# A change to a kernel

A Trainium2 kernel in raw Bass. Each change is traced through the code before it is run; then its result is given, and at the end why.

## The inputs

From the reference program:

~~~python
kernel_name = 'mk_dlrm_tower_d1_rec_r8_4334e6'
~~~

The reference program's inputs, by name, type and shape:

~~~text
dense_ctx: float32 [512, 16]
ids: int32 [512, 27]
tbl_0: float32 [125000, 128]
tbl_1: float32 [12500, 128]
tbl_2: float32 [12500, 128]
tbl_3: float32 [1250, 128]
tbl_4: float32 [12500, 128]
tbl_5: float32 [1000, 128]
tbl_6: float32 [12500, 128]
tbl_7: float32 [1250, 128]
tbl_8: float32 [1250, 128]
tbl_9: float32 [12500, 128]
tbl_10: float32 [1000, 128]
tbl_11: float32 [12500, 128]
tbl_12: float32 [1000, 128]
tbl_13: float32 [1250, 128]
tbl_14: float32 [12500, 128]
tbl_15: float32 [1250, 128]
tbl_16: float32 [1250, 128]
tbl_17: float32 [1250, 128]
tbl_18: float32 [1250, 128]
tbl_19: float32 [12500, 128]
tbl_20: float32 [1250, 128]
tbl_21: float32 [1250, 128]
tbl_22: float32 [1250, 128]
tbl_23: float32 [1000, 128]
tbl_24: float32 [1000, 128]
tbl_25: float32 [1000, 128]
tbl_26: float32 [1250, 128]
W_top1: float32 [367, 512]
b_top1: float32 [512]
W_top2: float32 [512, 256]
b_top2: float32 [256]
W_top3: float32 [256, 1]
~~~

## The kernel

This version passes the check below. Lines that stand in the diff are not repeated here, as marked.

~~~python
# ... lines 1 to 41 stand in the diff
            return ctx.enter_context(nc.sbuf_tensor(name, shape, dt))
        def pb(name, shape, dt=fp32):
            return ctx.enter_context(nc.psum_tensor(name, shape, dt))
        def sem(name):
            return ctx.enter_context(nc.semaphore(name))
        ids_sb = sb("ids_sb", [P, T, FG], i32)
        pick_ids = sb("pick_ids", [V, FP, B], i32)
        pick_half = sb("pick_half", [V, 2, B], fp16)
        row_int = sb("row_int", [V, 2, CM], i32)
        row_no = sb("row_no", [V, 2, CM])
        table = sb("table", [V, 2, CM, D])
        parts = sb("parts", [V, 2, 3, CM, D], bf16)
        hot = sb("hot", [V, 2, CM, B], bf16)
# ... lines 55 to 61 stand in the diff
        w3_sb = sb("w3_sb", [P, N2])
        b1_sb = sb("b1_sb", [P, N1])
        b2_sb = sb("b2_sb", [P, N2])
        h1 = sb("h1", [P, N1, P])
        h2 = sb("h2", [P, N2, P])
        y_sb = sb("y_sb", [1, B])
        psT = pb("psT", [P, 2, 4, P])
# ... lines 69 to 75 stand in the diff
        pad_zero = sem("pad_zero")
        w1_in = sem("w1_in")
        w2_in = sem("w2_in")
# ... lines 79 to 85 stand in the diff
        half_ready = sem("half_ready")
        hot_ready = sem("hot_ready")
        high_ready = sem("high_ready")
        rest_ready = sem("rest_ready")
# ... lines 90 to 103 stand in the diff
        h1_dve = sem("h1_dve")
        h1_act = sem("h1_act")
        h2_dve = sem("h2_dve")
# ... lines 107 to 144 stand in the diff
            sp.dma_start(ids_sb[:, :, :], ids.rearrange("(t p) f -> p t f", p=P)).then_inc(ids_in, 16)
            for k in range(FP):
# ... lines 147 to 171 stand in the diff
        @block.gpsimd
        def _(pool):
            pool.memset(ident[:, :], 0.0).then_inc(ident_zero, 1)
            pool.wait_ge(ident_zero, 1)
            pool.affine_select(out=ident[:, :], in_=ident[:, :], compare_op=ALU.not_equal, fill=1.0, base=0,
                               pattern=[[-1, P]], channel_multiplier=1).then_inc(ident_ready, 1)
            pool.iota(row_int[:, 0, :], pattern=[[1, CM]], base=0, channel_multiplier=min(CH)).then_inc(row_int_ready, 1)
            pool.iota(row_int[:, 1, :], pattern=[[1, CM]], base=0, channel_multiplier=max(CH)).then_inc(row_int_ready, 1)
# ... lines 180 to 249 stand in the diff
                    for k in range(N1):
# ... lines 251 to 256 stand in the diff
                    last = pe.matmul(psY, w3_sb[:, k:k + 1], h2[:, k, :], start=k == 0, stop=k == N2 - 1)
# ... lines 258 to 286 stand in the diff
                last.then_inc(hot_ready, 1)
            def split_rest(k):
                whole = table[:, k % 2, 0:CH[k], :]
                dve.wait_ge(high_ready, k + 1)
                dve.tensor_tensor(whole, whole, parts[:, k % 2, 0, 0:CH[k], :], ALU.subtract).then_inc(rest_ready, 1)
            def split_low(k):
# ... lines 293 to 389 stand in the diff
    from concourse.bass_utils import run_bass_kernel_spmd
# ... lines 391 to 417 stand in the diff
~~~

## The check

Each version is built for the chip and then run in the instruction-level simulator with its race detector on. The run must end, and the outputs must be finite and agree with the reference within bounds. A version can fail by a data race, a semaphore race, a deadlock, NaN or inf, wrong values, a read of memory that it has not written, or a refusal by the build. The simulator fills memory that was never written with NaN and refuses most reads of bytes that still belong to an earlier tile.

## Change 1, to the kernel above

~~~diff
--- before.py
+++ after.py
@@ -1,41 +1,42 @@
 import concourse.bass as bass
 from concourse import mybir
 from contextlib import ExitStack
-def dlrm_tower(nc, dense_rows, ids, picked_ids, tables, w1_rows, b1_cols, w2, b2_cols, w3_cols, out):
+def dlrm_tower(nc, dense_rows, ids, picked_ids, gathered_tables, picked_tables,
+               w1_chunks, b1_cols, w2, b2_cols, w3_cols, out):
     fp32 = mybir.dt.float32
+    bf16 = mybir.dt.bfloat16
+    fp16 = mybir.dt.float16
+    i32 = mybir.dt.int32
     ALU = mybir.AluOpType
     ACT = mybir.ActivationFunctionType
     P = 128
-    bf16 = mybir.dt.bfloat16
-    fp16 = mybir.dt.float16
-    i32 = mybir.dt.int32
     B, FG = ids.shape
     FP = picked_ids.shape[0]
     F = FG + FP
-    D = tables[0].shape[1]
+    D = gathered_tables[0].shape[1]
     T = B // P
     S = 4
     G = P // S
     Q = 32
-    SF = S * F
-    QUADS = [list(range(f, min(f + 4, FG))) for f in range(0, FG, 4)]
+    PLACE = list(range(FG - LATE)) + list(range(F - LATE, F))
+    ODD = (FG - LATE) % 4
+    QUADS = ([list(range(ODD))] if ODD else []) + [list(range(f, f + 4)) for f in range(ODD, FG, 4)]
     NQ = len(QUADS)
-    V = 125
-    CH = [tables[f].shape[0] // V for f in range(FG, F)]
-    CM = max(CH)
+    PICK_AT = FG - LATE
     GB = 4
     GU = 2 * GB
     U = G // GU
-    K = (F - 1) // 2
-    J = F + K
-    I = 9
-    NC = F // I
-    PAIRS = I * K
+    J = F - 1
+    W = (J - LATE) // 2
     DN = dense_rows.shape[0]
-    DENSE = [(0, P - PAIRS), (P - PAIRS, DN), (DN, DN)]
-    ROWS = [PAIRS + b - a for a, b in DENSE]
+    BLOCK_ROWS = [W * W, W * W, W * W, J * LATE]
+    ROWS = BLOCK_ROWS[:3] + [BLOCK_ROWS[3] + DN]
+    NC = len(ROWS)
     N1 = w2.shape[0] // P
     N2 = w2.shape[1] // P
+    V = 125
+    CH = [t.shape[0] // V for t in picked_tables]
+    CM = max(CH)
     ctx = ExitStack()
     with ctx:
         def sb(name, shape, dt=fp32):
@@ -55,7 +56,7 @@
         ident = sb("ident", [P, P])
         rows = sb("rows", [P, 2, FG, D])
         ET = sb("ET", [P, T, G, S, Q])
-        gram = sb("gram", [P, 2, F, G])
+        gram = sb("gram", [P, 2, J, G])
         zT = sb("zT", [P, T, NC, P])
         w1_sb = sb("w1_sb", [P, NC, N1 * P])
         w2_sb = sb("w2_sb", [P, N1, N2 * P])
@@ -69,7 +70,11 @@
         psG = pb("psG", [P, 2, 2, 512])
         psH = pb("psH", [P, 2, 4, P])
         psY = psH[0:1, 0, 3, :]
-        scratch = nc.dram_tensor("pairs_scratch", (T, P, J, G), fp32, kind="Internal").ap()
+        def h1_psum(t, n):
+            return psG[:, n // 2, n % 2, 0:P] if t == T - 1 else psH[:, n // 2, n % 2, :]
+        psP = psG[:, :, 0, :]
+        early = nc.dram_tensor("early_pairs", (T, 2, P, W * G), fp32, kind="Internal").ap()
+        late = nc.dram_tensor("late_pairs", (T, P, LATE * G), fp32, kind="Internal").ap()
         ids_in = sem("ids_in")
         ident_zero = sem("ident_zero")
         ident_ready = sem("ident_ready")
@@ -79,7 +84,7 @@
         small_in = sem("small_in")
         dense_in = sem("dense_in")
         gathered = [[sem(f"gathered_{t}_{q}") for q in range(NQ)] for t in range(T)]
-        pick_ids_in = sem("pick_ids_in")
+        pick_ids_in = [sem(f"pick_ids_in_{k}") for k in range(FP)]
         row_int_ready = sem("row_int_ready")
         row_no_ready = sem("row_no_ready")
         table_in = [sem(f"table_in_{k}") for k in range(FP)]
@@ -90,14 +95,17 @@
         middle_ready = sem("middle_ready")
         low_ready = sem("low_ready")
         filled = sem("filled")
+        picked = sem("picked")
+        picked_out = sem("picked_out")
         et_dve = sem("et_dve")
         et_act = sem("et_act")
         multiplied = sem("multiplied")
         gram_dve = sem("gram_dve")
         gram_act = sem("gram_act")
-        scratch_in = [sem(f"scratch_in_{t}") for t in range(T)]
-        z_in = [sem(f"z_in_{t}") for t in range(T)]
-        z_last_in = sem("z_last_in")
+        early_out = [sem(f"early_out_{t}") for t in range(T)]
+        late_out = [sem(f"late_out_{t}") for t in range(T)]
+        early_in = [sem(f"early_in_{t}") for t in range(T)]
+        late_in = [sem(f"late_in_{t}") for t in range(T)]
         l1_done = sem("l1_done")
         l2_done = sem("l2_done")
         l3_done = sem("l3_done")
@@ -107,38 +115,32 @@
         h2_act = sem("h2_act")
         y_ready = sem("y_ready")
         out_done = sem("out_done")
-        fills = []
-        for q in range(max(FP, NQ)):
-            fills += [("pick", k, None) for k in range(q, min(q + 1, FP))]
-            fills += [("quad", 0, x) for x in range(q, min(q + 1, NQ))]
-        FIRST = len(fills)
-        fills += [("quad", t, q) for t in range(1, T) for q in range(NQ)]
-        BY_DVE = [n >= FIRST and n % 2 == 0 for n in range(len(fills))]
+        BY_DVE = [n >= NQ and n % 2 == 0 for n in range(T * NQ)]
         def wait_copied(eng, n):
             if sum(BY_DVE[:n]):
                 eng.wait_ge(et_dve, sum(BY_DVE[:n]))
             if n - sum(BY_DVE[:n]):
                 eng.wait_ge(et_act, n - sum(BY_DVE[:n]))
-        def ring_views(n):
-            kind, t, q = fills[n]
-            if kind == "pick":
-                return (ET[:, :, :, :, FG + t],
-                        psT[:, n % 2, :, :].rearrange("d t (s g) -> d t g s", s=S))
-            fs = QUADS[q]
-            return (ET[:, t, :, :, fs[0]:fs[-1] + 1],
+        def quad_views(n):
+            fs = QUADS[n % NQ]
+            at = PLACE[fs[0]]
+            return (ET[:, n // NQ, :, :, at:at + len(fs)],
                     psT[:, n % 2, 0:len(fs), :].rearrange("d f (s g) -> d g s f", s=S))
-        def gram_view(t, u, s):
-            m = t * U + u
-            src = psG[Q * s:Q * (s + 1), m % 2, :, 0:GB * SF].rearrange(
-                "i b (g c) -> i b g c", c=SF)[:, :, :, F * s:F * (s + 1)]
-            dst = gram[Q * s:Q * (s + 1), t % 2, :, GU * u:GU * (u + 1)].rearrange(
-                "i j (b g) -> i b g j", b=2)
+        def units_of(t):
+            blocks = [(0, J)] if t < T - 1 else [(0, J - LATE)]
+            units = [(t, GU * u, GU, GB, a, b) for a, b in blocks for u in range(U)]
+            if t == T - 1:
+                units += [(t, G // 2 * h, G // 2, G // 2, J - LATE, J) for h in range(2)]
+            return units
+        UNITS = [u for t in range(T) for u in units_of(t)]
+        EARLY_UNITS = len(UNITS) - 2
+        def unit_views(m, s):
+            t, g, n, per_bank, a, b = UNITS[m]
+            w = b - a
+            src = psG[Q * s:Q * (s + 1), m % 2, 0:n // per_bank, 0:per_bank * S * w].rearrange(
+                "i b (g c) -> i b g c", c=S * w)[:, :, :, w * s:w * (s + 1)]
+            dst = gram[Q * s:Q * (s + 1), t % 2, a:b, g:g + n].rearrange("i j (b g) -> i b g j", g=per_bank)
             return dst, src
-        def read_pairs(eng, t, c, landed):
-            for s in range(S):
-                first = scratch[t, Q * s + I * c, I * c + 1:I * c + 2, :]
-                src = bass.AP(first.tensor, first.offset, [[(J + 1) * G, I], [G, K], [1, G]])
-                eng.dma_start(zT[0:PAIRS, t, c, G * s:G * (s + 1)], src).then_inc(landed, 16)
         block = ctx.enter_context(nc.Block())
         @block.sync
         def _(sp):
@@ -147,25 +149,48 @@
                 if k >= 2:
                     sp.wait_ge(low_ready, k - 1)
                 sp.dma_start(table[:, k % 2, 0:CH[k], :],
-                             tables[FG + k].rearrange("(p c) d -> p c d", c=CH[k])).then_inc(table_in[k], 16)
-            for c in range(NC):
-                sp.dma_start(w1_sb[0:ROWS[c], c, :], w1_rows[sum(ROWS[:c]):sum(ROWS[:c + 1]), :]).then_inc(w1_in, 16)
-            for c, (a, b) in enumerate(DENSE):
-                if b > a:
-                    sp.dma_start(zT[PAIRS:PAIRS + b - a, :, c, :],
-                                 dense_rows[a:b, :].rearrange("k (t p) -> k t p", p=P)).then_inc(dense_in, 16)
+                             picked_tables[k].rearrange("(p c) d -> p c d", c=CH[k])).then_inc(table_in[k], 16)
+            sp.dma_start(w1_sb[:, :, :], w1_chunks).then_inc(w1_in, 16)
+            sp.dma_start(zT[BLOCK_ROWS[3]:ROWS[3], :, 3, :],
+                         dense_rows.rearrange("k (t p) -> k t p", p=P)).then_inc(dense_in, 16)
             sp.dma_start(w2_sb[:, :, :], w2.rearrange("(k p) n -> p k n", p=P)).then_inc(w2_in, 16)
             sp.dma_start(b1_sb[:, :], b1_cols).then_inc(small_in, 16)
             sp.dma_start(b2_sb[:, :], b2_cols).then_inc(small_in, 16)
             sp.dma_start(w3_sb[:, :], w3_cols).then_inc(small_in, 16)
-            for t in range(T):
+            def write_early(t):
+                sp.dma_start(early[t].rearrange("b p c -> p b c"),
+                             gram[:, t % 2, 0:2 * W, :].rearrange("p (b j) g -> p b (j g)", b=2)
+                             ).then_inc(early_out[t], 16)
+            def write_late(t):
+                sp.dma_start(late[t], gram[:, t % 2, 2 * W:J, :].rearrange("p j g -> p (j g)")
+                             ).then_inc(late_out[t], 16)
+            def read_rows(t, c, block, i0, ni, w, landed):
+                src = block.rearrange("(s i) (j g) -> s i j g", s=S, g=G)[:, i0:i0 + ni, :, :].rearrange(
+                    "s i j g -> (i j) s g")
+                sp.dma_start(zT[0:ni * w, t, c, :].rearrange("r (s g) -> r s g", s=S), src).then_inc(landed, 16)
+            def read_early(t):
+                sp.wait_ge(early_out[t], 16)
+                read_rows(t, 0, early[t, 0], 0, W, W, early_in[t])
+                read_rows(t, 1, early[t, 1], 0, W, W, early_in[t])
+                read_rows(t, 2, early[t, 1], W, W, W, early_in[t])
+            def read_late(t):
+                sp.wait_ge(late_out[t], 16)
+                read_rows(t, 3, late[t], 0, J, LATE, late_in[t])
+            for t in range(T - 1):
                 sp.wait_ge(gram_dve, U * (t + 1))
                 sp.wait_ge(gram_act, U * (t + 1))
-                sp.dma_start(scratch[t, :, 0:F, :], gram[:, t % 2, :, :]).then_inc(scratch_in[t], 16)
-                sp.dma_start(scratch[t, :, F:J, :], gram[:, t % 2, 0:K, :]).then_inc(scratch_in[t], 16)
-                sp.wait_ge(scratch_in[t], 32)
-                for c in range(NC - 1 if t == T - 1 else NC):
-                    read_pairs(sp, t, c, z_in[t])
+                write_early(t)
+                write_late(t)
+                read_early(t)
+                read_late(t)
+            sp.wait_ge(gram_dve, EARLY_UNITS)
+            sp.wait_ge(gram_act, EARLY_UNITS)
+            write_early(T - 1)
+            read_early(T - 1)
+            sp.wait_ge(gram_dve, len(UNITS))
+            sp.wait_ge(gram_act, len(UNITS))
+            write_late(T - 1)
+            read_late(T - 1)
             sp.wait_ge(y_ready, T)
             sp.dma_start(out.rearrange("b o -> o b"), y_sb[:, :]).then_inc(out_done, 16)
             sp.wait_ge(out_done, 16)
@@ -180,70 +205,79 @@
             pool.wait_ge(ids_in, 16)
             for t in range(T):
                 if t >= 2:
-                    pool.wait_ge(filled, fills.index(("quad", t - 2, NQ - 1)) + 1)
+                    pool.wait_ge(filled, NQ * (t - 1))
                 for q in range(NQ):
                     for f in QUADS[q]:
                         pool.indirect_dma_start(
-                            out=rows[:, t % 2, f, :], out_offset=None, in_=tables[f],
+                            out=rows[:, t % 2, f, :], out_offset=None, in_=gathered_tables[f],
                             in_offset=bass.IndirectOffsetOnAxis(ap=ids_sb[:, t, f:f + 1], axis=0),
                         ).then_inc(gathered[t][q], 16)
-            pool.wait_ge(scratch_in[T - 1], 32)
-            read_pairs(pool, T - 1, NC - 1, z_last_in)
         @block.tensor
         def _(pe):
             def transposes(n):
-                _, t, q = fills[n]
+                t, q = divmod(n, NQ)
                 pe.wait_ge(gathered[t][q], 16 * len(QUADS[q]))
                 if n >= 2:
                     wait_copied(pe, n - 1)
                 for x, f in enumerate(QUADS[q]):
                     last = pe.transpose(psT[:, n % 2, x, :], rows[:, t % 2, f, :], ident[:, :])
                 last.then_inc(filled, 1)
-            def pick(n):
-                k = fills[n][1]
-                if n >= 2:
-                    wait_copied(pe, n - 1)
+            def pick(k):
+                if k >= 2:
+                    pe.wait_ge(picked_out, k - 1)
                 pe.wait_ge(hot_ready, k + 1)
                 for x, ready in enumerate((high_ready, middle_ready, low_ready)):
                     pe.wait_ge(ready, k + 1)
                     for c in range(CH[k]):
-                        last = pe.matmul(psT[:, n % 2, :, :].rearrange("d t p -> d (t p)"),
-                                         parts[:, k % 2, x, c, :], hot[:, k % 2, c, :],
+                        last = pe.matmul(psP[:, k % 2, :], parts[:, k % 2, x, c, :], hot[:, k % 2, c, :],
                                          start=x == 0 and c == 0, stop=x == 2 and c == CH[k] - 1)
-                last.then_inc(filled, 1)
-            def products(t):
-                wait_copied(pe, FIRST + NQ * t)
-                for u in range(U):
-                    m = t * U + u
-                    if m >= 2:
-                        pe.wait_ge(gram_dve, m - 1)
-                        pe.wait_ge(gram_act, m - 1)
-                    for x in range(GU):
-                        group = ET[:, t, GU * u + x, :, :]
-                        o = psG[:, m % 2, x // GB, SF * (x % GB):SF * (x % GB + 1)]
-                        last = pe.matmul(o, group.rearrange("d s f -> d (s f)"), group[:, :, 0:F], start=True, stop=True)
-                    last.then_inc(multiplied, 1)
-            def mlp(t):
-                if t < T - 1:
-                    pe.wait_ge(z_in[t], 16 * NC * S)
-                else:
-                    pe.wait_ge(z_in[t], 16 * (NC - 1) * S)
-                    pe.wait_ge(z_last_in, 16 * S)
+                last.then_inc(picked, 1)
+            def product_unit(m):
+                t, g, n, per_bank, a, b = UNITS[m]
+                if m >= 2:
+                    pe.wait_ge(gram_dve, m - 1)
+                    pe.wait_ge(gram_act, m - 1)
+                w = S * (b - a)
+                for x in range(n):
+                    group = ET[:, t, g + x, :, :]
+                    o = psG[:, m % 2, x // per_bank, w * (x % per_bank):w * (x % per_bank + 1)]
+                    last = pe.matmul(o, group.rearrange("d s f -> d (s f)"), group[:, :, a + 1:b + 1],
+                                     start=True, stop=True)
+                last.then_inc(multiplied, 1)
+            def layer1(t):
+                last_tile = t == T - 1
+                pe.wait_ge(early_in[t], 48)
                 if t == 0:
-                    pe.wait_ge(w1_in, 16 * NC)
-                    pe.wait_ge(dense_in, 32)
+                    pe.wait_ge(w1_in, 16)
+                    pe.wait_ge(dense_in, 16)
+                elif last_tile:
+                    pe.wait_ge(gram_dve, len(UNITS))
+                    pe.wait_ge(gram_act, len(UNITS))
                 else:
                     pe.wait_ge(y_ready, t)
                     pe.wait_ge(h2_act, t)
-                for n in range(N1):
-                    for c in range(NC):
-                        last = pe.matmul(psH[:, n // 2, n % 2, :], w1_sb[0:ROWS[c], c, P * n:P * (n + 1)],
-                                         zT[0:ROWS[c], t, c, :], start=c == 0, stop=c == NC - 1)
-                    if n % 2 == 1:
-                        last.then_inc(l1_done, 1)
+                def chunk(n, c):
+                    return pe.matmul(h1_psum(t, n), w1_sb[0:ROWS[c], c, P * n:P * (n + 1)], zT[0:ROWS[c], t, c, :],
+                                     start=c == 0, stop=c == NC - 1)
+                if last_tile:
+                    for n in range(N1):
+                        for c in range(NC - 1):
+                            chunk(n, c)
+                    pe.wait_ge(late_in[t], 16)
+                    for n in range(N1):
+                        last = chunk(n, NC - 1)
+                        if n % 2 == 1:
+                            last.then_inc(l1_done, 1)
+                else:
+                    pe.wait_ge(late_in[t], 16)
+                    for n in range(N1):
+                        for c in range(NC):
+                            last = chunk(n, c)
+                        if n % 2 == 1:
+                            last.then_inc(l1_done, 1)
+            def layer2(t):
                 if t == 0:
                     pe.wait_ge(w2_in, 16)
-                    pe.wait_ge(small_in, 48)
                 pe.wait_ge(h1_dve, 2 * (t + 1))
                 pe.wait_ge(h1_act, 2 * (t + 1))
                 for n in range(N2):
@@ -251,6 +285,9 @@
                         last = pe.matmul(psH[:, n, 2, :], w2_sb[:, k, P * n:P * (n + 1)], h1[:, k, :],
                                          start=k == 0, stop=k == N1 - 1)
                     last.then_inc(l2_done, 1)
+            def layer3(t):
+                if t == 0:
+                    pe.wait_ge(small_in, 48)
                 pe.wait_ge(h2_dve, t + 1)
                 pe.wait_ge(h2_act, t + 1)
                 for k in range(N2):
@@ -258,29 +295,52 @@
                 last.then_inc(l3_done, 1)
             pe.wait_ge(ident_ready, 1)
             pe.wait_ge(pad_zero, 1)
-            for n in range(FIRST):
-                if fills[n][0] == "pick":
-                    pick(n)
+            for x in range(max(FP, NQ)):
+                if x < FP:
+                    pick(x)
+                if x < NQ:
+                    transposes(x)
+            wait_copied(pe, NQ)
+            pe.wait_ge(picked_out, FP)
+            for u in range(U):
+                product_unit(u)
+            for t in range(1, T):
+                last_tile = t == T - 1
+                for q in range(NQ - 1):
+                    transposes(NQ * t + q)
+                    if not last_tile:
+                        for at, layer in LAYER_AT:
+                            if at == q:
+                                (layer1, layer2, layer3)[layer](t - 1)
+                if not last_tile:
+                    transposes(NQ * (t + 1) - 1)
+                    wait_copied(pe, NQ * (t + 1))
+                    for u in range(U):
+                        product_unit(U * t + u)
                 else:
-                    transposes(n)
-            products(0)
-            for t in range(1, T):
-                for q in range(NQ):
-                    transposes(FIRST + NQ * (t - 1) + q)
-                products(t)
-                mlp(t - 1)
-            mlp(T - 1)
+                    wait_copied(pe, NQ * (t + 1) - 1)
+                    for m in range(U * t, EARLY_UNITS):
+                        product_unit(m)
+                    transposes(NQ * (t + 1) - 1)
+                    wait_copied(pe, NQ * (t + 1))
+                    for m in range(EARLY_UNITS, len(UNITS)):
+                        product_unit(m)
+                    for t_of in (t - 1, t):
+                        layer1(t_of)
+                        layer2(t_of)
+                        layer3(t_of)
         @block.vector
         def _(dve):
-            def ring_copy(n):
+            def quad_copy(n):
                 if BY_DVE[n]:
                     dve.wait_ge(filled, n + 1)
-                    dve.tensor_copy(*ring_views(n)).then_inc(et_dve, 1)
+                    dve.tensor_copy(*quad_views(n)).then_inc(et_dve, 1)
             def make_hot(k):
-                if k >= 2:
-                    dve.wait_ge(filled, fills.index(("pick", k - 2, None)) + 1)
+                dve.wait_ge(pick_ids_in[k], 16)
                 dve.tensor_copy(pick_half[:, k % 2, :], pick_ids[:, k, :]).then_inc(half_ready, 1)
                 dve.wait_ge(half_ready, k + 1)
+                if k >= 2:
+                    dve.wait_ge(picked, k - 1)
                 for c in range(CH[k]):
                     no = row_no[:, int(CH[k] != min(CH)), c:c + 1]
                     last = dve.tensor_scalar(hot[:, k % 2, c, :], pick_half[:, k % 2, :], no, None, ALU.is_equal)
@@ -293,97 +353,145 @@
                 dve.wait_ge(middle_ready, k + 1)
                 dve.tensor_tensor(parts[:, k % 2, 2, 0:CH[k], :], table[:, k % 2, 0:CH[k], :],
                                   parts[:, k % 2, 1, 0:CH[k], :], ALU.subtract).then_inc(low_ready, 1)
-            def gram_copies(t):
+            def unit_copies(m):
+                t = UNITS[m][0]
                 if t >= 2:
-                    dve.wait_ge(scratch_in[t - 2], 32)
-                for u in range(U):
-                    dve.wait_ge(multiplied, t * U + u + 1)
-                    dve.tensor_copy(*gram_view(t, u, 0))
-                    dve.tensor_copy(*gram_view(t, u, 1)).then_inc(gram_dve, 1)
-            def relus(t):
+                    dve.wait_ge(early_out[t - 2], 16)
+                    dve.wait_ge(late_out[t - 2], 16)
+                dve.wait_ge(multiplied, m + 1)
+                dve.tensor_copy(*unit_views(m, 0))
+                dve.tensor_copy(*unit_views(m, 1)).then_inc(gram_dve, 1)
+            def relu1(t):
                 dve.wait_ge(l1_done, 2 * t + 1)
                 for n in range(2):
-                    dve.tensor_scalar(h1[:, n, :], psH[:, 0, n, :], b1_sb[:, n:n + 1], 0.0, ALU.add, ALU.max
+                    dve.tensor_scalar(h1[:, n, :], h1_psum(t, n), b1_sb[:, n:n + 1], 0.0, ALU.add, ALU.max
                                       ).then_inc(h1_dve, 1)
+            def relu2(t):
                 dve.wait_ge(l2_done, N2 * t + 1)
                 dve.tensor_scalar(h2[:, 0, :], psH[:, 0, 2, :], b2_sb[:, 0:1], 0.0, ALU.add, ALU.max
                                   ).then_inc(h2_dve, 1)
+            def take_y(t):
                 dve.wait_ge(l3_done, t + 1)
                 dve.tensor_copy(y_sb[:, P * t:P * (t + 1)], psY).then_inc(y_ready, 1)
-            dve.memset(ET[:, :, :, :, F:Q].rearrange("d t g s f -> d (t g s) f"), 0.0).then_inc(pad_zero, 1)
             dve.wait_ge(row_int_ready, 2)
             dve.tensor_copy(row_no[:, :, :], row_int[:, :, :]).then_inc(row_no_ready, 1)
+            dve.memset(ET[:, :, :, :, F:Q].rearrange("d t g s f -> d (t g s) f"), 0.0).then_inc(pad_zero, 1)
             dve.wait_ge(row_no_ready, 1)
-            dve.wait_ge(pick_ids_in, 16)
             for k in range(FP):
                 make_hot(k)
                 split_rest(k)
                 split_low(k)
             dve.wait_ge(small_in, 48)
-            gram_copies(0)
+            for m in range(U):
+                unit_copies(m)
             for t in range(1, T):
-                for q in range(NQ):
-                    ring_copy(FIRST + NQ * (t - 1) + q)
-                gram_copies(t)
-                relus(t - 1)
-            relus(T - 1)
+                last_tile = t == T - 1
+                for q in range(NQ - 1):
+                    quad_copy(NQ * t + q)
+                    if not last_tile:
+                        for at, layer in LAYER_AT:
+                            if at == q:
+                                (relu1, relu2, take_y)[layer](t - 1)
+                if not last_tile:
+                    quad_copy(NQ * (t + 1) - 1)
+                    for u in range(U):
+                        unit_copies(U * t + u)
+                else:
+                    for m in range(U * t, EARLY_UNITS):
+                        unit_copies(m)
+                    quad_copy(NQ * (t + 1) - 1)
+                    for m in range(EARLY_UNITS, len(UNITS)):
+                        unit_copies(m)
+                    for t_of in (t - 1, t):
+                        relu1(t_of)
+                        relu2(t_of)
+                        take_y(t_of)
         @block.scalar
         def _(act):
-            def ring_copy(n):
+            def quad_copy(n):
                 if not BY_DVE[n]:
                     act.wait_ge(filled, n + 1)
-                    act.copy(*ring_views(n)).then_inc(et_act, 1)
+                    act.copy(*quad_views(n)).then_inc(et_act, 1)
+            def pick_copy(k):
+                act.wait_ge(picked, k + 1)
+                act.copy(ET[:, :, :, :, PICK_AT + k], psP[:, k % 2, :].rearrange("d (t s g) -> d t g s", t=T, s=S)
+                         ).then_inc(picked_out, 1)
             def split(k):
                 whole = table[:, k % 2, 0:CH[k], :]
                 act.wait_ge(table_in[k], 16)
                 if k >= 2:
-                    act.wait_ge(filled, fills.index(("pick", k - 2, None)) + 1)
+                    act.wait_ge(picked, k - 1)
                 act.copy(parts[:, k % 2, 0, 0:CH[k], :], whole).then_inc(high_ready, 1)
                 act.wait_ge(rest_ready, k + 1)
                 act.copy(parts[:, k % 2, 1, 0:CH[k], :], whole).then_inc(middle_ready, 1)
-            def gram_copies(t):
+            def unit_copies(m):
+                t = UNITS[m][0]
                 if t >= 2:
-                    act.wait_ge(scratch_in[t - 2], 32)
-                for u in range(U):
-                    act.wait_ge(multiplied, t * U + u + 1)
-                    act.copy(*gram_view(t, u, 2))
-                    act.copy(*gram_view(t, u, 3)).then_inc(gram_act, 1)
-            def relus(t):
+                    act.wait_ge(early_out[t - 2], 16)
+                    act.wait_ge(late_out[t - 2], 16)
+                act.wait_ge(multiplied, m + 1)
+                act.copy(*unit_views(m, 2))
+                act.copy(*unit_views(m, 3)).then_inc(gram_act, 1)
+            def relu1(t):
                 act.wait_ge(l1_done, 2 * t + 2)
                 for n in range(2, 4):
-                    act.activation(h1[:, n, :], psH[:, 1, n - 2, :], ACT.Relu, bias=b1_sb[:, n:n + 1]
-                                   ).then_inc(h1_act, 1)
+                    act.activation(h1[:, n, :], h1_psum(t, n), ACT.Relu, bias=b1_sb[:, n:n + 1]).then_inc(h1_act, 1)
+            def relu2(t):
                 act.wait_ge(l2_done, N2 * (t + 1))
                 act.activation(h2[:, 1, :], psH[:, 1, 2, :], ACT.Relu, bias=b2_sb[:, 1:2]).then_inc(h2_act, 1)
-            act.dma_start(pick_ids[:, :, :], picked_ids.partition_broadcast(V)).then_inc(pick_ids_in, 16)
+            for k in range(FP):
+                act.dma_start(pick_ids[:, k, :], picked_ids[k].partition_broadcast(V)).then_inc(pick_ids_in[k], 16)
             split(0)
-            for n in range(FIRST):
-                if fills[n][0] == "pick" and fills[n][1] + 1 < FP:
-                    split(fills[n][1] + 1)
-                ring_copy(n)
+            for x in range(max(FP, NQ)):
+                if x + 1 < FP:
+                    split(x + 1)
+                if x < FP:
+                    pick_copy(x)
+                if x < NQ:
+                    quad_copy(x)
             act.wait_ge(small_in, 48)
-            gram_copies(0)
+            for m in range(U):
+                unit_copies(m)
             for t in range(1, T):
-                for q in range(NQ):
-                    ring_copy(FIRST + NQ * (t - 1) + q)
-                gram_copies(t)
-                relus(t - 1)
-            relus(T - 1)
-def pair_rows(features, n_dense):
-    n_features = len(features)
-    half, each = (n_features - 1) // 2, n_features // 3
-    base = n_features * (n_features - 1) // 2
-    order, dense = [], 0
-    for c in range(3):
-        for i in range(each * c, each * (c + 1)):
-            for k in range(1, half + 1):
-                a, b = sorted((features[i], features[(i + k) % n_features]))
-                order.append(a * n_features - a * (a + 1) // 2 + b - a - 1)
-        more = min(n_dense - dense, 128 - each * half)
-        order += [base + dense + x for x in range(more)]
-        dense += more
-    return order
-PICKED = 6
+                last_tile = t == T - 1
+                for q in range(NQ - 1):
+                    quad_copy(NQ * t + q)
+                    if not last_tile:
+                        for at, layer in LAYER_AT:
+                            if at == q and layer < 2:
+                                (relu1, relu2)[layer](t - 1)
+                if not last_tile:
+                    quad_copy(NQ * (t + 1) - 1)
+                    for u in range(U):
+                        unit_copies(U * t + u)
+                else:
+                    for m in range(U * t, EARLY_UNITS):
+                        unit_copies(m)
+                    quad_copy(NQ * (t + 1) - 1)
+                    for m in range(EARLY_UNITS, len(UNITS)):
+                        unit_copies(m)
+                    for t_of in (t - 1, t):
+                        relu1(t_of)
+                        relu2(t_of)
+def feature_order(sizes, picked):
+    by_size = sorted(range(len(sizes)), key=lambda f: (-sizes[f], f))
+    gather, pick = by_size[:-picked], by_size[-picked:]
+    return gather, pick, gather[:-LATE] + pick + gather[-LATE:]
+def chunk_rows(features, n_dense):
+    n = len(features)
+    w = (n - 1 - LATE) // 2
+    def pair(i, j):
+        a, b = sorted((features[i], features[j]))
+        return a * n - a * (a + 1) // 2 + b - a - 1 if i < j else -1
+    chunks = [[pair(i, j) for i in range(w) for j in range(1, w + 1)],
+              [pair(i, j) for i in range(w) for j in range(w + 1, 2 * w + 1)],
+              [pair(i, j) for i in range(w, 2 * w) for j in range(w + 1, 2 * w + 1)],
+              [pair(i, j) for i in range(n - 1) for j in range(n - LATE, n)]]
+    chunks[3] += [n * (n - 1) // 2 + x for x in range(n_dense)]
+    return [c + [-1] * (128 - len(c)) for c in chunks]
+LATE = 4
+PICKED = 7
+LAYER_AT = [(1, 0), (2, 1), (3, 2)]
 def kernel(**inputs):
     import numpy as np
     import concourse.bacc as bacc
@@ -391,27 +499,32 @@
     def columns(v):
         return np.ascontiguousarray(np.asarray(v).reshape(-1, 128).T)
     ids = np.asarray(inputs["ids"])
-    by_size = sorted(range(ids.shape[1]), key=lambda f: (-inputs[f"tbl_{f}"].shape[0], f))
-    gathered, picked = by_size[:-PICKED], by_size[-PICKED:]
-    features = gathered + picked
     n_dense = inputs["dense_ctx"].shape[1]
+    gather, pick, order = feature_order([inputs[f"tbl_{f}"].shape[0] for f in range(ids.shape[1])], PICKED)
+    w1 = np.asarray(inputs["W_top1"])
+    w1_chunks = np.zeros((128, 4, w1.shape[1]), w1.dtype)
+    for c, chunk in enumerate(chunk_rows(order, n_dense)):
+        for p, row in enumerate(chunk):
+            if row >= 0:
+                w1_chunks[p, c] = w1[row]
     arrays = {
         "in_dense": np.ascontiguousarray(np.asarray(inputs["dense_ctx"]).T),
-        "in_ids": np.ascontiguousarray(ids[:, gathered]),
-        "in_picked_ids": np.ascontiguousarray(ids[:, picked].T),
-        "in_w1": np.ascontiguousarray(np.asarray(inputs["W_top1"])[pair_rows(features, n_dense)]),
+        "in_ids": np.ascontiguousarray(ids[:, gather]),
+        "in_picked_ids": np.ascontiguousarray(ids[:, pick].T),
+        "in_w1": w1_chunks,
         "in_b1": columns(inputs["b_top1"]),
         "in_w2": np.ascontiguousarray(inputs["W_top2"]),
         "in_b2": columns(inputs["b_top2"]),
         "in_w3": columns(inputs["W_top3"]),
     }
-    for f in features:
+    for f in order:
         arrays[f"in_tbl_{f}"] = np.ascontiguousarray(inputs[f"tbl_{f}"])
     nc = bacc.Bacc("TRN2", target_bir_lowering=False, num_devices=1)
     aps = {name: nc.dram_tensor(name, a.shape, mybir.dt.from_np(a.dtype), kind="ExternalInput").ap()
            for name, a in arrays.items()}
     out = nc.dram_tensor("out_y", (ids.shape[0], 1), mybir.dt.float32, kind="ExternalOutput").ap()
     dlrm_tower(nc, aps["in_dense"], aps["in_ids"], aps["in_picked_ids"],
-               [aps[f"in_tbl_{f}"] for f in features], aps["in_w1"], aps["in_b1"], aps["in_w2"], aps["in_b2"], aps["in_w3"], out)
+               [aps[f"in_tbl_{f}"] for f in gather], [aps[f"in_tbl_{f}"] for f in pick],
+               aps["in_w1"], aps["in_b1"], aps["in_w2"], aps["in_b2"], aps["in_w3"], out)
     r = run_bass_kernel_spmd(nc, [arrays], core_ids=[0])
     return r.results[0]["out_y"]
~~~

### Trace

1. The hunks in the diff's order.
 - Signature and constants: tables split into gathered and picked; PLACE, ODD, QUADS, PICK_AT, J=F-1, W=(J-LATE)/2, BLOCK_ROWS, ROWS, NC=4.
 - Buffers: gram [P,2,J,G]; zT gets 4 chunks; psP aliases psG bank 0 of each half; h1_psum uses psG for the last tile; DRAM scratch becomes early and late.
 - Semaphores: pick_ids_in per k, picked, picked_out, early/late out/in.
 - Views: quad_views, UNITS, unit_views.
 - SP: one w1 DMA, one dense DMA, write/read early and late.
 - Pool: filled threshold NQ*(t-1); last read removed.
 - PE, DVE, ACT: picks, product units and MLP layers are reordered.
 - Host: chunk_rows and w1_chunks.

2. Sizes. y_sb [1,B] and psP's 512 columns (hot is CH x B, psT viewed as 4 x 128) give B=512, T=4. S=4, G=32, Q=32, GU=8, U=4. The old code has NC = F//9 with three DENSE chunks and pair_rows with n//3, so F=27, K=13, PAIRS=117. Then J=26, W=(26-4)/2=11, W*W=121, J*LATE=104. DENSE gave 11 rows to chunk 0 and DN-11 to chunk 1, with DN at most 22; old total is 351+DN. New ROWS[3]=104+DN, which fits 128 for DN≤24. chunk_rows pads to 128 and SP loads all 128, so the widths agree. FP=7, FG=20; ODD=(16)%4=0; QUADS are five groups of four, NQ=5. PLACE = 0..15 then 23..26. PICK_AT=16, so picks fill 16..22 and the last quad 23..26. All 27 columns of ET are covered, and 27..31 come from the memset.

3. Does the pair layout cover each pair once? Unit gram column j holds the product with feature j+1, because rhs is group[:, :, a+1:b+1] and j runs a..b. Chunk 0: i 0..10, j 0..10, feature 1..11. Chunk 1: i 0..10 with features 12..22. Chunk 2: i 11..21 with features 12..22. Chunk 3: i 0..25 with features 23..26. A pair i<j≤22 has i≤10 (chunks 0, 1) or i in 11..21 with j≥12 (chunk 2). Complete, and the i≥j entries have zero weights. The device order in read_rows is (i j), j inner; chunk_rows uses i outer, j inner. These agree. Zero weights multiply finite data.

4. Gram partition layout: out row d of lhsT (s f) = 32s+f; 128 rows. Block s needs columns s*w..: rhs group[:, :, a+1:b+1] orders (s, f), width 4*26=104 per group, 4 per bank gives 416≤512. unit_views takes Q*s rows and w*s columns. Tail units: last tile early blocks (0,22), width 88*4=352; late units w=4, S*w=16, n=16, per_bank=16, 256 columns in one bank; n//per_bank=1. dst rearrange (b g) with g=16 gives b=1. Four dims i b g j match dst i b g j. U late halves h=0,1 cover g 0..31.

5. UNITS count: 3 tiles*4 + 4 + 2 = 18; EARLY_UNITS=16. PE range(U*3=12,16), then 16,17. SP waits U*(t+1) for t<3 match one increment per unit. With m>=2, the wait gram_dve ≥ m-1 proves that unit m-2 is read. Each engine increments on its second copy only; in-order datapath completion covers the first, as the Trainium skill's PSUM page calls the DVE and ACT queues strict FIFO. The printed old copies had the same form with the same increment.

6. psP and psG aliasing. Pick k writes psG[:, k%2, 0, :], and picked_out ≥ k-1 means pick k-2 copied. The first product units wait picked_out ≥ 7. Good. Pick accumulation group: nothing else uses the bank meanwhile, since transposes go to psT.

7. psH and psG in layer 1. h1_psum for t<3: psH[:, n//2, n%2]. psH is [P,2,4,128] fp32, so one bank per first index: bank 0 holds n=0,1, h2 n=0 (index 2), and psY (index 3). Could an engine touch the bank while PE writes it? Layer1(t-1) for t=1 (tile 0): first use. relu1 DVE on bank 0 after l1_done 1, while PE may be writing n=2,3 in bank 1: distinct. ACT waits l1_done 2t+2 for bank 1. Layer2 waits h1_dve and h1_act, both engines finished. Layer2 n=0 writes bank 0, DVE reads bank 0 after l2_done 2t+1 while PE writes bank 1. Layer3 waits h2_dve and h2_act, writes bank 0 row 0; take_y waits l3_done. Layer1(1) waits y_ready 1 and h2_act 1. Fine.

8. Last tile: order layer1(2), layer2(2), layer3(2), then layer1(3). Layer1(3) writes psG banks, h1_psum(3,n)= psG[:, n//2, n%2, 0:128]: four separate banks, each with one group, so interleaved starts cannot clear each other. It waits gram_dve and gram_act 18, so psG reads ended. h1 overwrite by relu1(3): layer2(2) matmuls read h1; relu1(3) waits l1_done 7, later on PE. Order: PE matmuls complete in order. ACT's 8 likewise. Layer2(3) writes psH bank 0 index 2: must follow take_y(2) on DVE reading bank 0 — layer2(3) waits h1_dve 8, which DVE increments after take_y(2). ACT's h2 read of bank 1: h1_act 8 follows it. Closed. h2 overwrite at relu2(3) after l2_done 7, later than layer3(2). h1_dve counts 2 per tile: 2(t+1) matches.

9. relu1(t-1) for middle tiles, t=1,2: PE schedule quad q transposes 5t+q then layer at q=1,2,3. layer1(0) at t=1 needs early_in[0] 48 and late_in[0] 16. SP gives these after gram counts 4, met by unit copies of tile 0. DVE and ACT follow the same order, so wait cycles need checking. PE layer1 at q=1 waits SP reads, and at t=2 also y_ready 1 and h2_act 1; DVE meanwhile did quad copies. layer2 at q=2 waits relu1, which DVE runs after quad_copy(q=1), filled 5t+2, already transposed. Then take_y after quad_copy q=3. No cycle. t=3 defers layer1(2) past units; the z reads of tile 2 need gram 12, already there.

10. Deadlock at the first ramp: PE pick(0) needs hot_ready, high/middle/low. ACT split(0), then x=0: split(1), pick_copy(0), quad_copy(0). split(1) waits rest_ready 2, DVE split_rest(1) after make_hot(1) and split_low(0); none needs pick_copy. x=1: split(2) waits picked 1, from pick(0). make_hot(2) waits picked 1. PE: pick(0), transposes(0), pick(1), transposes(1), pick(2) waits picked_out 1; transposes(2) waits et_act 1. ACT supplies both. SP table k≥2 waits low_ready k-1. pick_half k%2 overwritten at k=2: its readers are DVE compares, and make_hot(2)'s cast comes before the picked wait; DVE awaited half_ready and then high/middle waits. Did the hot(0) compares finish? PE's pick(0) waited hot_ready, but DVE at k=2 has not waited picked. However split_rest(0) and its high_ready wait do not follow hot_ready on DVE. Middle_ready 1, which DVE waits for in split_low(0), follows rest_ready 1, the increment of a DVE instruction behind those compares, in FIFO completion; so this WAR is ordered.

11. pad_zero now after row_no copy; PE waits pad_zero before starting, DVE precedes it with row_int_ready 2 from Pool. No cycle. Does the memset touch ET columns 27..31 only; disjoint from copies.

12. gram slots: unit_copies at t≥2 waits early_out and late_out[t-2]. SP write_late(T-1) reads gram 22..25; late unit copies write them while write_early(3) reads columns 0..21. Disjoint in elements. ET last quad of tile 3: early units read columns 1..22 as rhs, but lhsT is the full group with "group.rearrange("d s f -> d (s f)")", all 32 columns.

13. Who has written ET[:, 3, :, :, 23:27] when early units 12..15 run? PE order is "wait_copied(pe, NQ * (t + 1) - 1)", product_unit 12..15, then transposes(19), whose quad_copy(19) writes fs=16..19 at PLACE 23..26. The memset covers only F:Q = 27..31. So LDWEIGHTS reads columns 23..26 of each s block, never written for t=3: NaN fill. The output rows 32s+23..26 are then NaN in psG, and unit_views copies all Q rows, i 0..31, into gram. read_rows uses i 0..10 and 11..21 for the early blocks, so those NaN rows never reach zT, yet the read itself is of unwritten memory. Is there any earlier write to tile 3's slots? ET is [P,T,...] with a slot per tile, and picks write 16..22. None of the printed lines writes them. sb("ET") is a raw allocation.

14. Does the simulator refuse a read of never-written bytes or only produce NaN? The check says it "fills memory that was never written with NaN", and lists both "NaN or inf" and "a read of memory that it has not written" as failures. The matmul at unit 12 reads unwritten SBUF; the operand and its product contain NaN. There is also the write of quad_copy(19) against those reads: quad_copy waits filled 20, from transposes(19) after units 12..15 on PE, so ordered, no race.

15. Remaining: read DMA semaphores early_in 3*16=48, correct; early_out 16 one DMA. w1_in 16, dense_in 16 match. The early DMA writes rows of all partitions, NaN rows included, to DRAM. Pool filled NQ*(t-1): t=2 waits 5, tile 0's transposes done.

16. Weighing: waits, banks and layout close. The certain fault on every schedule is the stationary operand of units 12..15 reading ET columns 23..26 of tile 3 before any write. It shows as NaN in the product, on the way into psG and gram, though the output rows used remain finite. The forecast is failure by NaN at that matmul, with a plain unwritten-read report the near alternative.

Verdict before the run: it produces NaN or inf (chance of passing: 12 in 100).

### Result

The version read memory that it had not written, or went out of bounds.

~~~text
RuntimeError: Attempt to read data for sbuf tensor ET (id: 16) accessed memory that's partially uninitialized
~~~

## Trying a fix

Step 13 found it: the refused sbuf tensor ET (id: 16) is the stationary operand of units 12 to 15, and its uninitialized part is tile 3's columns 23 to 26. Zeroing them before `pad_zero` fills the early operand while keeping the late quad late.

~~~diff
--- before.py
+++ after.py
@@ -376,5 +376,5 @@
             dve.wait_ge(row_int_ready, 2)
             dve.tensor_copy(row_no[:, :, :], row_int[:, :, :]).then_inc(row_no_ready, 1)
-            dve.memset(ET[:, :, :, :, F:Q].rearrange("d t g s f -> d (t g s) f"), 0.0).then_inc(pad_zero, 1)
+            dve.memset(ET[:, :, :, :, F - LATE:Q].rearrange("d t g s f -> d (t g s) f"), 0.0).then_inc(pad_zero, 1)
             dve.wait_ge(row_no_ready, 1)
             for k in range(FP):
~~~

The memset now covers columns 23 to 31, so every column of the early operand is written. Output rows 23 to 26 become zero, and the early chunks read only rows 0 to 21. The new risk is a later quad copy overwriting memset bytes, but each waits on `filled`, which PE raises only after its `pad_zero` wait. No count or space total changes. A fault hidden behind this stop remains possible. Chance of passing: 88 in 100.

The patched version passed the check.

The run confirms that the unwritten read is gone and that no second fault showed in the check; it was not run on a chip. The patch cures the read by defining the bytes before PE starts, adding no wait. The early products keep their place before the last quad. The memset writes more than needed: tiles 0 to 2 already receive columns 23 to 26 from their own copies before their products.

## Why change 1 failed

By the check, a `pe.matmul` operand may not be read unwritten, even where the result is discarded. The passing kernel waited for `FIRST + NQ * t` copies, every quad of tile t among them, before its products.

The zeros feed no result: by the `lhsT.T @ rhs` of the Trainium skill's TensorE page, each stationary column affects only its own output row. A chip's outputs would therefore not change (not run): only the checker objects.

The trace in hindsight. Step 13 decided it. Step 16 is false in "The forecast is failure by NaN at that matmul": the run stopped at the read itself, which step 14 had listed. For the same reason, the NaN that steps 13 to 16 carry into the product, `psG`, `gram` and DRAM was never made in this run. Step 13's own finding, that those rows "never reach zT", already spoke against NaN in an output. The first result settles step 14's question of refusal against NaN. The patched version then passed with the waits as they stood, which agrees with steps 5 to 12 and with step 14's ordering of quad 19's copy. One clause of step 10, that `split_rest(0)` and its wait "do not follow hot_ready on DVE", is false as to program order: `make_hot(k)` stands before `split_rest(k)`, and the step's own conclusion rests on that order and holds.

To carry over. When products are moved ahead of the last writer of part of a tile, check the columns taken by the stationary operand as well as the moving one.
